# A change to a kernel

A Trainium2 kernel in raw Bass. Each change is traced through the code before it is run; then its result is given, and at the end why.

## The inputs

The reference program's inputs, by name, type and shape:

~~~text
L0_attn_x: float32 [4, 256, 256]
L0_attn_Wq: float32 [256, 256]
L0_attn_bq: float32 [256]
L0_attn_Wk: float32 [256, 256]
L0_attn_bk: float32 [256]
L0_attn_Wv: float32 [256, 256]
L0_attn_bv: float32 [256]
L0_attn_Wo: float32 [256, 256]
L0_attn_bo: float32 [256]
L0_ffn_router_weight: float32 [64, 256]
L0_ffn_gate_up_proj: float32 [64, 256, 192]
L0_ffn_down_proj: float32 [64, 96, 256]
L0_c: float32 [4, 256]
L0_wmod: float32 [256, 1536]
~~~

## The kernel

This version passes the check below. Parts that the changes do not touch are left out, as marked.

~~~python
import concourse.bass as bass
from concourse import mybir
from contextlib import ExitStack
def adaln_moe_program(nc, x, wqkvT, bias, woT, routerT, gate_up, down, cond, wmod,
                      rope, consts, token_ids, token_row, out):
    FP32, BF16, FP16 = mybir.dt.float32, mybir.dt.bfloat16, mybir.dt.float16
    I32, U32, FP32R = mybir.dt.int32, mybir.dt.uint32, mybir.dt.float32r
    ACT, ALU, AX = mybir.ActivationFunctionType, mybir.AluOpType, mybir.AxisListType
    B, S, H = x.shape
    P = 128
    TPB = S // P
    HC = H // P
    NH = 16
    D = H // NH
    E, _, GU = gate_up.shape
    I = GU // 2
    K = 8
    CAP = 128
    TOK = B * S
    SLOTS = E * CAP
    ROW = H + 4
    NACC = 3
    RING = 16
    SPREAD = tuple(range(8, 58, 7))
    OWN = SPREAD + tuple(range(E - 4, E))
    ADDED = tuple(e for e in range(E) if e not in OWN)
    NADD = len(ADDED)
    NPICK = len(OWN)
    NSPREAD = len(SPREAD)
    QUARTER = TOK // 4
    LOW_BITS = 12
    CUTS = 4
    ACCROWS = TOK + CAP
    EW = HC * (GU + 1) + H
    EARLY = 32
    GRP = 8
    SCALE = 1.0 / float(D) ** 0.5
    EPS = 1e-5
    FAR = -3.0e38
    BIGSLOT = 2 * SLOTS
    BEHIND = (6, 7)
    SCATTERED = K * (B * TPB - 1) - len(BEHIND)
    slot_rows = nc.dram_tensor("slot_rows", [SLOTS, ROW], FP32, kind="Internal").ap()
    sums = [nc.dram_tensor(f"sum{a}", [ACCROWS, H], FP32, kind="Internal").ap() for a in range(NACC)]
    mod_dram = nc.dram_tensor("mod_rows", [B, 2 * H], FP32, kind="Internal").ap()
    ctx = ExitStack()
    with ctx:
        def sb(name, shape, dt=FP32):
            return ctx.enter_context(nc.sbuf_tensor(name, shape, dt))
        def sem(name):
            return ctx.enter_context(nc.semaphore(name))
# ... lines 52 to 62 left out
        NXE = 8
# ... lines 64 to 90 left out
        SC = TPB * S - P
        scratch = region(arena, EARLY * EW, E * EW)
        last_probs = scratch([3, 512])
        v_aug = scratch([TPB, NH, 32])
        qT = scratch([NH // 2, S], FP16)
        last_att = scratch([512])
        att_tok = scratch([TPB, H])
# ... lines 98 to 110 left out
        rope1 = scratch([TPB, 2 * H])
        q_split = scratch([TPB, NH, 4, D], FP16)
        k_split = scratch([TPB, NH, 4, D], FP16)
        wqkv_sb = scratch([HC, 3 * H])
        AFTER_PV = 5
        AFTER_O = 8
        AFTER_RESIDUAL = 11
        AFTER_QK = 19
        ANYTIME = 28
        at = EARLY * EW + 3 * 512 + TPB * NH * 32
        before = region(arena, at, at + NH * S // 4)
        bias_p = before([3, P], BF16, parts=4 * H // P)
        at += NH * S // 4 + 512
        before = region(arena, at, at + TPB * H)
        bias_f = before([2, P], parts=4 * H // P)
        at += TPB * H + 2 * HC * S + HC * H + 3 * H
        before = region(arena, at, at + 2 * 4 * SC)
        wmod_sb = before([HC, 6 * H])
        early = region(stage, 0, stage.shape[1])
        rope_sb = sb("rope_sb", [P, TPB, 2, D])
        kz = sb("kz", [P, NH, S], FP16)
        kz_part = [kz[:, 2 * n:2 * n + 2, :].bitcast(FP32).rearrange("p a d -> p (a d)") for n in range(8)]
        ye_ring = [ye_more[:, n, :] for n in range(5)] + kz_part[4:8] + kz_part[0:4]
        ye_ring += [rows[:, t, 0:H] for t in range(TPB)] + [zero_row[:, 0:H]]
        sent = early([2, TPB, ROW])
        sent_idx = early([2, TPB, K], U32)
        rows2 = early([TPB, ROW])
        slot_idx2 = early([TPB, K], U32)
        ident16 = early([P], FP16)
        identb = early([P], BF16)
        maskb = early([P], BF16)
        maskTb = early([P], BF16)
        prefixb = early([P], BF16)
        onesb = sb("onesb", [P, P], BF16)[:, :]
        pickb = early([NH, P], BF16)
        ones3 = early([P], BF16, parts=3)
        bias3 = early([4 * H], BF16, parts=3)
        condT = sb("condT", [P, 4, HC, B])
        modT = sb("modT", [P, 4, B])
        modT2 = sb("modT2", [P, 4, B])
        stats = sb("stats", [P, B * TPB, 6])
        mv1 = sb("mv1", [P, B * TPB, 2])
        neg_mean = sb("neg_mean", [P, B * TPB])
        dump = h2T
        rs1 = sb("rs1", [P, 4, B * TPB])
        mv2 = sb("mv2", [P, TPB, 2])
        rs2 = sb("rs2", [P, 4, TPB])
        rmax = sb("rmax", [P, TPB, NH])
        negr = early([TPB, NH])
        neg2 = early([TPB, P // NH, NH], BF16)
        negT = early([S], BF16)
        rden = sb("rden", [P, TPB, NH])
        logit = early([TPB, E])
        logit_rep = early([TPB, E])
        top8 = sb("top8", [P, TPB, K])
        exp8 = sb("exp8", [P, TPB, K])
        sum8 = sb("sum8", [P, TPB])
        sel = early([TPB, E], BF16)
        seen = early([TPB + 1, E], BF16)
        code = early([2, TPB, E])
        code8 = sb("code8", [P, TPB, K])
        slot_idx = sb("slot_idx", [P, TPB, K], U32)
        bank = [ctx.enter_context(nc.psum_tensor(f"bank{i}", [P, 512], FP32)) for i in range(8)]
        bank16 = [b[:, :].bitcast(FP16) for b in bank]
        bankb = [b[:, :].bitcast(BF16) for b in bank]
        s_c = sem("consts_loaded")
        s_rt = sem("rope_and_tokens_loaded")
        s_m = sem("wmod_loaded")
        s_x0 = sem("first_x_loaded")
        s_x = sem("x_loaded")
        s_w2 = sem("wo_and_router_loaded")
        s_w = sem("attn_weights_loaded")
        s_bias = sem("bias_loaded")
# ... lines 184 to 220 left out
        a_kT = sem("kT_ready")
        p_s1 = sem("scores_for_max")
        v_max = sem("max_taken")
        v_neg = sem("neg_max_split")
        p_negT = sem("neg_max_T")
        a_negT = sem("neg_max_T_ready")
# ... lines 227 to 232 left out
        p_attT = sem("attT_in_bank")
        a_attT = sem("attT_ready")
# ... lines 235 to 294 left out
        def picked(n, c0, c1):
            return own[n][:, c0:c1]
        def own_high(n):
            return own[n][:, TOK:TOK + H]
        def own_low(n):
            return own[n][:, TOK + H:TOK + 2 * H]
        def sum_of(i):
            return i % NACC
        def adds_before(i, a):
            return sum(1 for n in range(i) if sum_of(n) == a)
        fold_order = sorted(range(NACC), key=lambda a: max(i for i in range(NADD) if sum_of(i) == a))
        whole = fold_order[0]
        def late_bank(b, t):
            return bank[b + t][:, 0:H] if b == B - 1 else bank[b][:, t * H:(t + 1) * H]
        ALL = range(TPB)
        chunks = [(g, 0, 4, 0) for g in range(4)] + [(g, i0, 2, 1) for g in range(4) for i0 in (0, 2)]
        def back_bank(what, alt):
            return bank[{"attT": (6, 3), "o": (7, 1, 0), "h2T": (0, 2), "router": (7, 1)}[what][alt]]
        def probs_last(n):
            return last_probs[:, n % 3, :]
        def tiles(ts):
            return slice(ts[0], ts[-1] + 1)
        def own_rows(b):
            return isinstance(b, int) and b == B - 2
        def rows_of(b):
            return rows2 if own_rows(b) else rows
        def slots_of(b):
            return slot_idx2 if own_rows(b) else slot_idx
        def wait_rows_free(eng, b):
            eng.wait_ge(g_free, (1, 2, 1, 3)[b] if isinstance(b, int) else b + 1)
        def router_column(k, e0, e1):
            c = k * (GU + 1) + GU
            return expert_w[:, e0:e1, c:c + 1]
        def router_entries(k, e0, e1):
            return router_sb[:, k, e0:e1].rearrange("p (e o) -> p e o", o=1)
        r2 = rope2.rearrange("p (t h) -> p t h", t=TPB)
        def rope_part(t, n):
            return (rope1[:, t, n * H:(n + 1) * H].rearrange("p (h o d) -> p h o d", h=NH, o=1)
                    .broadcast_to([P, NH, 2, D]))
        block = ctx.enter_context(nc.Block())
        def linker(eng, chain):
            n = [0]
            def link(ins):
                n[0] += 1
                ins.then_inc(chain, 1)
                eng.wait_ge(chain, n[0])
            def clear():
                eng.sem_clear(chain)
                n[0] = 0
            return link, clear
# ... lines 345 to 364 left out
            def load_experts(e0, n, s):
                some = bass.ds(e0, n)
                for k in range(HC):
                    sp.dma_start(expert_w[:, some, k * (GU + 1):k * (GU + 1) + GU],
                                 gate_up[some, k * P:(k + 1) * P, :].rearrange("e p f -> p e f")).then_inc(s, 16)
                sp.dma_start(expert_w[0:I, some, HC * (GU + 1):EW],
                             down[some, :, :].rearrange("e i h -> i e h")).then_inc(s, 16)
            sp.wait_ge(s_zero, 1)
            def fill_slots(n):
                sp.dma_start(slot_rows[n * 1024:(n + 1) * 1024, :].rearrange("(e c) r -> c e r", c=CAP),
                             zero_row[:, None, :].broadcast_to([P, 8, ROW])).then_inc(s_fill, 16)
# ... lines 376 to 400 left out
            def load_slots(i, j, first):
                e = GRP * i + j
                if not first:
                    sp.wait_ge(v_meta, e - GRP + 1)
                    sp.wait_ge(p_xeT, e - GRP + 1)
                sp.dma_start(xe[:, j, :], slot_rows.rearrange("(e c) r -> c e r", c=CAP)[:, e, :]).then_inc(xe_ld[j], 16)
# ... lines 407 to 413 left out
            def load_eight(i):
                for j in range(GRP):
                    load_slots(i, j, False)
# ... lines 417 to 437 left out
        def _(pool):
# ... lines 439 to 450 left out
            def fresh_rows(b):
                r = rows_of(b)
                nc.gpsimd.memset(r[:, :, H + 3:H + 4], 0.0)
                return nc.gpsimd.tensor_copy(r[:, :, H + 2:H + 3].bitcast(I32),
                                             tok[:, TPB * b:TPB * (b + 1)].rearrange("p (t o) -> p t o", o=1))
# ... lines 456 to 467 left out
            nc.gpsimd.tensor_copy(prefixb, cst[:, 3 * P:4 * P])
            nc.gpsimd.tensor_copy(pickb[:, :, :], cst[:, 4 * P:4 * P + NH, None].broadcast_to([P, NH, P])).then_inc(g_csts, 1)
            pool.wait_ge(s_w2, 32)
            for k in range(HC):
                nc.gpsimd.tensor_copy(router_column(k, 0, EARLY), router_entries(k, 0, EARLY)).then_inc(g_rcol, 1)
            pool.wait_ge(s_fill, 16 * (8 + NACC))
            def beside_last_attention(n):
                c = B - 1
                if n in (4, 5, 6, 7, 8, 9):
                    pool.wait_ge(p_s2, 12 * c + 1 + n)
                elif n == 10:
                    pool.wait_ge(p_pv, 4 * c + 8)
                elif n == 12:
                    pool.wait_ge(p_attT, B + 1)
                elif n == 14:
                    pool.wait_ge(p_o, B + 1)
# ... lines 484 to 512 left out
            def scatter(b):
# ... lines 514 to 522 left out
                for t in range(TPB):
                    pool.wait_ge(v_slot, TPB * b + t + 1)
                    for k in range(K):
                        if b < B - 2:
                            beside(b, K * t + k)
                        elif b == B - 2:
                            beside_last_attention(K * t + k)
                        pool.indirect_dma_start(
                            slot_rows, bass.IndirectOffsetOnAxis(ap=idx[:, t, k:k + 1], axis=0),
                            src[:, t, :], None, bounds_check=last_slot,
                            oob_is_err=False).then_inc(g_scat, 16)
                        if b < B - 2 and (t, k) == (0, 0):
                            fresh_rows((1, B - 1)[b]).then_inc(g_free, 1)
            def scatter_last(t, k, signal):
                pool.indirect_dma_start(
                    slot_rows, bass.IndirectOffsetOnAxis(ap=slots_of(B - 1)[:, t, k:k + 1], axis=0),
                    rows_of(B - 1)[:, t, :], None, bounds_check=last_slot, oob_is_err=False).then_inc(signal, 16)
# ... lines 540 to 544 left out
            for k in range(K):
                if k not in BEHIND:
                    scatter_last(0, k, g_scat)
            pool.wait_ge(a_rows, B + 1)
# ... lines 549 to 553 left out
            def add_expert(i, e):
                a = sum_of(i)
                pool.wait_ge(v_ye, e + 1)
                where = bass.IndirectOffsetOnAxis(ap=meta[:, 2, e:e + 1].bitcast(U32), axis=0)
                if adds_before(i, a):
                    pool.wait_ge(added[a], 16 * adds_before(i, a))
                    pool.indirect_dma_start(sums[a], where, ye_ring[i % RING], None,
                                            compute_op=ALU.add).then_inc(added[a], 16)
                else:
                    pool.indirect_dma_start(sums[a], where, ye_ring[i % RING], None).then_inc(added[a], 16)
# ... lines 564 to 566 left out
        def _(act):
# ... lines 568 to 571 left out
            def rstd_guess(rs):
                link(nc.scalar.activation(rs[:, 1, :], rs[:, 0, :], ACT.Ln))
                return nc.scalar.activation(rs[:, 2, :], rs[:, 1, :], ACT.Exp, scale=-0.5)
            act.wait_ge(v_var1, 1)
            rstd_guess(rs1[:, :, 0:TPB]).then_inc(a_rs1, 1)
            act.wait_ge(v_modT, 1)
            def front(it):
                act.wait_ge(p_xnT, it + 1)
                for k in range(HC):
                    nc.scalar.activation(h1T[:, k, :], bank[3][:, k * S:(k + 1) * S], ACT.Identity,
                                         bias=modT[:, k, bass.ts(it, 1)], scale=modT[:, 2 + k, bass.ts(it, 1)]).then_inc(a_h1T, 1)
            def high(it, t):
                act.wait_ge(v_rope, TPB * it + t + 1)
                nc.scalar.activation(q_split[:, t, :, 0:2, :], rope_part(t, 0), ACT.Copy).then_inc(a_hi, 1)
                nc.scalar.activation(k_split[:, t, :, 0::2, :], rope_part(t, 1), ACT.Copy).then_inc(a_hi, 1)
            def softmax(b, it):
                n = 0
                for g in range(4):
                    if g >= 2:
                        act.wait_ge(p_pv, 4 * b + g - 1)
                    for part in range(3):
                        act.wait_ge(p_s2, 12 * b + n + 1)
                        dst = probT[:, g % 2, part * 512:(part + 1) * 512]
                        nc.scalar.activation(dst, bank[4 + n % 3][:, :], ACT.Exp, scale=SCALE).then_inc(a_exp, 1)
                        n += 1
                    if it is not None and g in (1, 2):
                        high(it, g - 1)
                    if g >= 2:
                        half = g - 2
                        act.wait_ge(p_pv, 4 * b + 2 * half + 2)
                        nc.scalar.activation(att_sb[:, half, :], bank[7][:, :], ACT.Copy).then_inc(a_att, 1)
            def v_copy(it):
                act.wait_ge(p_v, TPB * (it + 1))
                nc.scalar.activation(v_aug[:, :, :, 0:D], bank[3][:, :].rearrange("p (t h d) -> p t h d", t=TPB, h=NH),
                                     ACT.Copy).then_inc(a_vaug, 1)
            def k_copy(it, t):
                act.wait_ge(p_qkT, 4 * it + 2 * t + 2)
                src = bank16[(0, 3)[t]].rearrange("p (g q) -> p g q", q=P)
                for half in range(2):
                    r = slice(64 * half, 64 * half + 64)
                    nc.scalar.activation(kz[r, half::2, t * P:(t + 1) * P], src[r, :, :], ACT.Copy).then_inc(a_kT, 1)
            def att_copy(ts, n, alt):
                act.wait_ge(p_attT, n)
                q = slice(ts[0] * P, (ts[-1] + 1) * P)
                nc.scalar.activation(attT[:, :, q], back_bank("attT", alt)[:, :].rearrange("p (k q) -> p k q", k=HC)[:, :, q],
                                     ACT.Copy).then_inc(a_attT, 1)
            def rstd(ts, n):
                act.wait_ge(v_x2, n)
                rstd_guess(rs2[:, :, tiles(ts)]).then_inc(a_rs2, 1)
            def h2_normalise(b, ts, n):
                act.wait_ge(v_nm, n)
                for t in ts:
                    nc.scalar.activation(r2[:, t, :], x_sb[:, TPB * b + t, :], ACT.Identity, bias=rs2[:, 1, t:t + 1],
                                         scale=rs2[:, 3, t:t + 1]).then_inc(a_xn2, 1)
            def h2_copy(b, ts, n, alt):
                act.wait_ge(p_h2T, n)
                q = slice(ts[0] * P, (ts[-1] + 1) * P)
                for k in range(HC):
                    src = back_bank("h2T", alt)[:, k * S:(k + 1) * S]
                    nc.scalar.activation(h2T[:, k, q], src[:, q], ACT.Identity, bias=modT2[:, k, bass.ds(b, 1)],
                                         scale=modT2[:, HC + k, bass.ds(b, 1)]).then_inc(a_h2T, 1)
            def rows_copy(b, ts, n, alt):
                act.wait_ge(p_rows, n)
                wait_rows_free(act, b)
                src = back_bank("h2T", alt)[:, :].rearrange("p (t h) -> p t h", t=TPB)
                nc.scalar.activation(rows_of(b)[:, tiles(ts), 0:H], src[:, tiles(ts), :], ACT.Copy).then_inc(a_rows, 1)
            def exp_sums(b, ts, n):
                act.wait_ge(v_top, n)
                for t in ts:
                    nc.scalar.activation(exp8[:, t, :], top8[:, t, :], ACT.Exp, bias=rows_of(b)[:, t, H:H + 1],
                                         accum_out=sum8[:, t:t + 1]).then_inc(a_sum, 1)
            def negs(it):
                act.wait_ge(p_negT, it + 1)
                nc.scalar.activation(negT, bankb[0][:, 0:S], ACT.Copy).then_inc(a_negT, 1)
            def statistics(n0, n1):
                for n in range(n0, n1):
                    link(nc.scalar.activation(dump[:, n % TPB, :], x_sb[:, n, :], ACT.Identity, scale=1.0 / H,
                                              accum_out=mv1[:, n, 0:1]))
                link(nc.scalar.activation(neg_mean[:, n0:n1], mv1[:, n0:n1, 0], ACT.Copy, scale=-1.0 / float(H) ** 0.5))
                for n in range(n0, n1):
                    last = nc.scalar.activation(dump[:, n % TPB, :], x_sb[:, n, :], ACT.Square, scale=1.0 / float(H) ** 0.5,
                                                bias=neg_mean[:, n:n + 1], accum_out=mv1[:, n, 1:2])
                    if n < n1 - 1:
                        link(last)
                last.then_inc(a_stat, 1)
# ... lines 657 to 660 left out
            rstd_guess(rs1[:, :, TPB:2 * TPB]).then_inc(a_rs1, 1)
            high(0, 0)
            high(0, 1)
            act.wait_ge(g_csts, 1)
            v_copy(0)
# ... lines 666 to 674 left out
            def last_exp(n):
                if n >= 3:
                    act.wait_ge(p_pv, 4 * (B - 1) + (n - 2 if n < 8 else 5 + (n - 7) // 2))
                act.wait_ge(p_s2, 12 * (B - 1) + n + 1)
                nc.scalar.activation(probs_last(n), bank[1 + n % 2 if n < 4 else 4 + n % 3][:, :], ACT.Exp,
                                     scale=SCALE).then_inc(a_exp, 1)
            def last_att_copy(t):
                act.wait_ge(p_pv, 4 * (B - 1) + 4 * (t + 1))
                if t:
                    act.wait_ge(p_attq, TPB * (B - 1) + t)
                nc.scalar.activation(last_att, bank[(3, 2)[t]][:, :], ACT.Copy).then_inc(a_att, 1)
            def last_negs(t):
                act.wait_ge(p_negT, B + t)
                q = slice(t * P, (t + 1) * P)
                nc.scalar.activation(negT[:, q], bankb[(3, 0)[t]][:, q], ACT.Copy).then_inc(a_negT, 1)
# ... lines 690 to 762 left out
            def high_of_own(n):
                act.wait_ge(v_cut, n + 1)
                nc.scalar.activation(own_high(n), own_cut[:, n % CUTS, :], ACT.Copy).then_inc(a_high, 1)
# ... lines 766 to 772 left out
        def _(pe):
            mm = nc.tensor.matmul
            def keep_warm(n, idle=bank[0]):
                for _ in range(n):
                    mm(idle[:, :], onesb, onesb[:, None, :].broadcast_to([P, 4, P]), start=True, stop=True)
# ... lines 778 to 787 left out
            def mod_columns(n0, n1):
                pe.wait_ge(s_m, 16)
                for n in range(n0, n1):
                    c = (n - 4 + HC) % (4 * HC)
                    for k in range(HC):
                        last = mm(bank[7][:, c * B:(c + 1) * B], wmod_sb[:, k, n * P:(n + 1) * P], condT[:, 3, k, :],
                                  start=k == 0, stop=k == HC - 1)
                last.then_inc(p_mod, 1)
            def mod_transpose():
                pe.wait_ge(v_mod, 1)
                nc.tensor.transpose(bank[7][0:B * 2 * HC, P:2 * P], gates.rearrange("p b n -> p (b n)"),
                                    ident).then_inc(p_modR, 1)
            def front(it):
                if not isinstance(it, int) or it > 0:
                    pe.wait_ge(a_kT, 2 * TPB * it)
                pe.wait_ge(v_xn, it + 1)
                for t in range(TPB):
                    for k in range(HC):
                        last = nc.tensor.transpose(bank[3][:, k * S + t * P:k * S + (t + 1) * P],
                                                   xn[:, t, k * P:(k + 1) * P], ident)
                last.then_inc(p_xnT, 1)
            def qkv(it, t, what=(0, 1)):
                pe.wait_ge(a_h1T, HC * (it + 1))
                for n in what:
                    dst, c0, c1 = ((bank[1 + t][:, :], 0, 2 * H), (bank[3][:, t * H:(t + 1) * H], 2 * H, 3 * H))[n]
                    for k in range(HC):
                        mm(dst, h1T[:, k, t * P:(t + 1) * P], wqkv_sb[:, k, c0:c1], start=k == 0, stop=False)
                    if isinstance(it, int) and it == 0 and t == 0:
                        pe.wait_ge(s_b3, 48)
                    mm(dst, ones3, bias3[:, c0:c1], start=False, stop=True).then_inc((p_qkv, p_v)[n], 1)
            def split_transposes(it, t):
                pe.wait_ge(v_split, TPB * it + t + 1)
                if t == 1:
                    pe.wait_ge(a_vaug, it + 1)
                for src, bk in ((q_split, (1, 2)[t]), (k_split, (0, 3)[t])):
                    flat = src[:, t, :, :, :].rearrange("p h a c -> p (h a c)")
                    for g in range(NH // 2):
                        last = nc.tensor.transpose(bank16[bk][:, g * P:(g + 1) * P], flat[:, g * P:(g + 1) * P], ident16)
                    last.then_inc(p_qkT, 1)
            def scores_for_max(it, n0, n1, b):
                for n in range(n0, n1):
                    g, i0, nh, qt = chunks[n]
                    if n in (0, 4):
                        pe.wait_ge(v_qT, TPB * it + qt + 1)
                        pe.wait_ge(a_kT, 2 * (TPB * it + qt + 1))
                    heads = groups[g][i0:i0 + nh]
                    bk = bank[4 + n % 3]
                    if n >= 3:
                        pe.wait_ge(v_max, 12 * it + n - 2)
                    w = (qt + 1) * P
                    view = bk[:, 0:len(heads) * w].rearrange("p (h k) -> p h k", k=w)
                    mm(view[:, :, w - P:w], identb, maskb[:, None, :].broadcast_to([P, len(heads), P]),
                       start=True, stop=False, skip_group_check=True)
                    for i, h in enumerate(heads):
                        last = mm(view[:, i, :], qT[:, h // 2, qt * P:(qt + 1) * P], kz[:, h, 0:w],
                                  start=False, stop=i == len(heads) - 1, skip_group_check=True)
                    last.then_inc(p_s1, 1)
            def neg_transposes(it):
                pe.wait_ge(v_neg, it + 1)
                if not isinstance(it, int) or it > 0:
                    pe.wait_ge(a_rows, it)
                for t in range(TPB):
                    last = nc.tensor.transpose(bankb[0][:, t * P:(t + 1) * P],
                                               neg2[:, t, :, :].rearrange("p c h -> p (c h)"), identb)
                last.then_inc(p_negT, 1)
# ... lines 853 to 888 left out
            def att_transposes(b):
                pe.wait_ge(a_att, 2 * b + 2)
                for t in range(TPB):
                    for g in range(4):
                        last = nc.tensor.transpose(bank[4 + t][:, g * P:(g + 1) * P],
                                                   att_sb[:, g // 2, (g % 2) * S + t * P:(g % 2) * S + (t + 1) * P], ident)
                    last.then_inc(p_attq, 1)
            def out_transposes(b, ts, alt):
                for t in ts:
                    pe.wait_ge(v_att, TPB * b + t + 1)
                    for k in range(HC):
                        last = nc.tensor.transpose(back_bank("attT", alt)[:, k * S + t * P:k * S + (t + 1) * P],
                                                   att_tok[:, t, k * P:(k + 1) * P], ident)
                last.then_inc(p_attT, 1)
            def o_proj(ts, n, alt, signal=p_o):
                pe.wait_ge(a_attT, n)
                for t in ts:
                    dst = back_bank("o", alt)[:, t * H:(t + 1) * H]
                    for k in range(HC):
                        mm(dst, attT[:, k, t * P:(t + 1) * P], wo_sb[:, k, :], start=k == 0, stop=False)
                    last = mm(dst, ones3, bias3[:, 3 * H:4 * H], start=False, stop=True)
                last.then_inc(signal, 1)
            def h2_transposes(b, ts, n, alt):
                for t in ts:
                    pe.wait_ge(a_xn2, TPB * b + t + 1)
                    for k in range(HC):
                        last = nc.tensor.transpose(back_bank("h2T", alt)[:, k * S + t * P:k * S + (t + 1) * P],
                                                   r2[:, t, k * P:(k + 1) * P], ident)
                last.then_inc(p_h2T, 1)
            def rows_transposes(ts, alt):
                for t in ts:
                    for k in range(HC):
                        last = nc.tensor.transpose(back_bank("h2T", alt)[:, t * H + k * P:t * H + (k + 1) * P],
                                                   h2T[:, k, t * P:(t + 1) * P], ident)
                last.then_inc(p_rows, 1)
            def router(ts, n, alt):
                pe.wait_ge(a_h2T, HC * n)
                for t in ts:
                    for k in range(HC):
                        last = mm(back_bank("router", alt)[:, t * E:(t + 1) * E], h2T[:, k, t * P:(t + 1) * P],
                                  router_sb[:, k, :], start=k == 0, stop=k == HC - 1)
                last.then_inc(p_log, 1)
            def ranks(ts, n, alt):
                pe.wait_ge(v_sel, n)
                for t in ts:
                    dst = back_bank("router", alt)[:, 256 + t * E:256 + (t + 1) * E]
                    mm(dst, prefixb, sel[:, t, :], start=True, stop=False)
                    last = mm(dst, onesb, seen[:, t, :], start=False, stop=True)
                last.then_inc(p_cum, 1)
            def one_round(it):
                b = it - 1
                attend(b)
                split_transposes(it, 0)
                att_transposes(b)
                split_transposes(it, 1)
                out_transposes(b, ALL, 0)
                scores_for_max(it, 0, 2, b)
                o_proj((0,), it, 2, p_o_front)
                o_proj((1,), it, 0)
                front(it + 1)
                scores_for_max(it, 2, 5, b)
                qkv(it + 1, 0, (0,))
                scores_for_max(it, 5, 6, b)
                qkv(it + 1, 0, (1,))
                scores_for_max(it, 6, 7, b)
                h2_transposes(b, ALL, it, 0)
                scores_for_max(it, 7, 9, b)
                router(ALL, it, 0)
                rows_transposes(ALL, 0)
                scores_for_max(it, 9, 11, b)
                qkv(it + 1, 1, (0,))
                ranks(ALL, it, 0)
                scores_for_max(it, 11, 12, b)
                qkv(it + 1, 1, (1,))
                neg_transposes(it)
            def last_scores(n):
                g, t, kt = (n, 0, 0) if n < 4 else ((n - 4) // 2, 1, n % 2)
                if 2 <= n < 4:
                    pe.wait_ge(a_exp, 12 * (B - 1) + n - 1)
                elif n >= 7:
                    pe.wait_ge(a_exp, 12 * (B - 1) + n - 2)
                view = bank[1 + n % 2 if n < 4 else 4 + n % 3][:, :].rearrange("p (h q) -> p h q", q=P)
                if t == kt:
                    mm(view, identb, maskTb[:, None, :].broadcast_to([P, 4, P]),
                       start=True, stop=False, skip_group_check=True)
                for i, h in enumerate(groups[g]):
                    mm(view[:, i, :], kz[:, h, kt * P:(kt + 1) * P], qT[:, h // 2, t * P:(t + 1) * P],
                       start=t != kt and i == 0, stop=False, skip_group_check=True)
                    last = mm(view[:, i, :], pickb[:, h, :], negT[:, t * P:(t + 1) * P],
                              start=False, stop=i == 3, skip_group_check=True)
                last.then_inc(p_s2, 1)
            def last_values(t, g):
                pe.wait_ge(a_exp, 12 * (B - 1) + (g + 1 if t == 0 else 2 * g + 6))
                for kt in range(t + 1):
                    slot = probs_last(g if t == 0 else 4 + 2 * g + kt)
                    for i, h in enumerate(groups[g]):
                        last = mm(bank[(3, 2)[t]][32 * i:32 * i + 32, g * P:(g + 1) * P], v_aug[:, kt, h, :],
                                  slot[:, i * P:(i + 1) * P], start=kt == 0, stop=kt == t, skip_group_check=True)
                last.then_inc(p_pv, 1)
            def last_att_transposes(t):
                pe.wait_ge(a_att, 2 * (B - 1) + t + 1)
                for g in range(4):
                    last = nc.tensor.transpose(bank[(1, 5)[t]][:, g * P:(g + 1) * P],
                                               last_att[:, g * P:(g + 1) * P], ident)
                last.then_inc(p_attq, 1)
            def last_neg_transposes(t):
                pe.wait_ge(v_neg, B + t)
                if t == 1:
                    pe.wait_ge(a_rows, B - 1)
                nc.tensor.transpose(bankb[(3, 0)[t]][:, t * P:(t + 1) * P],
                                    neg2[:, t, :, :].rearrange("p c h -> p (c h)"), identb).then_inc(p_negT, 1)
            def last_round():
                it, b = B - 1, B - 2
# ... lines 1002 to 1005 left out
                out_transposes(b, ALL, 0)
                scores_for_max(it, 0, 2, b)
                o_proj((0,), it, 0, p_o_front)
                o_proj((1,), it, 1)
                scores_for_max(it, 2, 5, b)
                keep_warm(6)
                scores_for_max(it, 5, 7, b)
                h2_transposes(b, ALL, it, 0)
                scores_for_max(it, 7, 8, b)
                last_neg_transposes(0)
                router(ALL, it, 0)
                scores_for_max(it, 8, 9, b)
                pe.wait_ge(a_negT, B)
                last_scores(0)
                last_scores(1)
                rows_transposes(ALL, 0)
                scores_for_max(it, 9, 10, b)
                ranks(ALL, it, 0)
                last_scores(2)
# ... lines 1025 to 1177 left out
        def _(dve):
            link, clear = linker(dve, vch)
            V = nc.vector
            V.memset(onesb, 1.0).then_inc(v_ones, 1)
            dve.wait_ge(a_tanh, 1)
            link(V.scalar_tensor_tensor(condT[:, 2, :, :], condT[:, 1, :, :], 1.0, condT[:, 0, :, :], ALU.add, ALU.mult))
            V.tensor_scalar(condT[:, 3, :, :], condT[:, 2, :, :], 0.5, None, ALU.mult).then_inc(v_silu, 1)
            def statistics(n0, n1):
                for n in range(n0, n1):
                    link(V.bn_stats(stats[:, n, :], x_sb[:, n, :]))
                for n in range(n0, n1):
                    link(V.bn_aggr(mv1[:, n, :], stats[:, n, :]))
                V.tensor_scalar(rs1[:, 0, n0:n1], mv1[:, n0:n1, 1], EPS, None, ALU.add).then_inc(v_var1, 1)
            def refine(rs):
                link(V.scalar_tensor_tensor(rs[:, 1, :], rs[:, 2, :], -0.5, rs[:, 2, :], ALU.mult, ALU.mult))
                link(V.tensor_tensor(rs[:, 1, :], rs[:, 1, :], rs[:, 0, :], ALU.mult))
                link(V.scalar_tensor_tensor(rs[:, 3, :], rs[:, 1, :], 1.5, rs[:, 2, :], ALU.add, ALU.mult))
            dve.wait_ge(s_x0, 16)
            statistics(0, TPB)
            dve.wait_ge(a_rs1, 1)
            refine(rs1[:, :, 0:TPB])
            def modulation_front():
                dve.wait_ge(p_modT, 1)
                modv = bank[4][:, 0:4 * B].rearrange("p (n b) -> p n b", b=B)
                link(V.tensor_copy(modT[:, 0:2, :], modv[:, 0:2, :]))
                V.tensor_scalar(modT[:, 2:4, :], modv[:, 2:4, :], 1.0, None, ALU.add).then_inc(v_modT, 1)
            def modulation_columns():
                dve.wait_ge(p_mod, 2)
                cols = bank[7][:, 0:B * 4 * HC].rearrange("p (n b) -> p n b", b=B)
                link(V.tensor_copy(modT2[:, 0:HC, :], cols[:, 2 * HC:3 * HC, :]))
                link(V.tensor_scalar(modT2[:, HC:2 * HC, :], cols[:, 3 * HC:4 * HC, :], 1.0, None, ALU.add))
                g = gates
                link(V.tensor_copy(g, bank[7][:, 0:B * 2 * HC].rearrange("p (n b) -> p b n", b=B)))
                link(V.tensor_scalar(mod_t[:, 0, :, :], g, 0.0, 2.0, ALU.is_ge, ALU.mult))
                link(V.tensor_scalar(mod_t[:, 0, :, :], mod_t[:, 0, :, :], 1.0, None, ALU.subtract))
                link(V.scalar_tensor_tensor(mod_t[:, 1, :, :], g, -1.0, g, ALU.mult, ALU.max))
                V.scalar_tensor_tensor(g, mod_t[:, 1, :, :], 0.25, mod_t[:, 0, :, :], ALU.max,
                                       ALU.mult).then_inc(v_mod, 1)
            def normalise(it):
                for t in range(TPB):
                    n = TPB * it + t
                    ins = V.tensor_scalar(xn[:, t, :], x_sb[:, n, :], mv1[:, n, 0:1], rs1[:, 3, bass.ts(n, 1)],
                                          ALU.subtract, ALU.mult)
                    if t == TPB - 1:
                        ins.then_inc(v_xn, 1)
                    else:
                        link(ins)
            def rope_tile(it, t):
                dve.wait_ge(p_qkv, TPB * it + t + 1)
                qk = bank[1 + t][:, :]
                pairs = qk.rearrange("p (m i two) -> p m i two", i=D // 2, two=2)
                r2 = rope2.rearrange("p (m i two) -> p m i two", i=D // 2, two=2)
                heads = 2 * NH
                cos = rope_sb[:, t, 0, None, :].broadcast_to([P, heads, D])
                sin = rope_sb[:, t, 1, :].rearrange("p (i two) -> p i two", two=2)
                link(V.tensor_tensor(rope1[:, t, :].rearrange("p (m d) -> p m d", d=D),
                                     qk.rearrange("p (m d) -> p m d", d=D), cos, ALU.mult))
                for o in range(2):
                    link(V.tensor_tensor(r2[:, :, :, o], pairs[:, :, :, 1 - o],
                                         sin[:, None, :, o].broadcast_to([P, heads, D // 2]), ALU.mult))
                V.tensor_tensor(rope1[:, t, :], rope1[:, t, :], rope2, ALU.add).then_inc(v_rope, 1)
                dve.wait_ge(v_rope, TPB * it + t + 1)
            def low(it, t):
                dve.wait_ge(a_hi, 2 * (TPB * it + t + 1))
                link(V.tensor_tensor(q_split[:, t, :, 2:4, :], rope_part(t, 0), q_split[:, t, :, 0:2, :], ALU.subtract))
                V.tensor_tensor(k_split[:, t, :, 1::2, :], rope_part(t, 1), k_split[:, t, :, 0::2, :],
                                ALU.subtract).then_inc(v_split, 1)
            def q_copy(it, t):
                dve.wait_ge(p_qkT, 4 * it + 2 * t + 1)
                src = bank16[(1, 2)[t]].rearrange("p (g q) -> p g q", q=P)
                V.tensor_copy(qT[:, :, t * P:(t + 1) * P], src).then_inc(v_qT, 1)
            def maxima(it, n0, n1):
                for n in range(n0, n1):
                    g, i0, nh, qt = chunks[n]
                    par, half = g // 2, g % 2
                    dve.wait_ge(p_s1, 12 * it + n + 1)
                    w = (qt + 1) * P
                    src = bank[4 + n % 3][:, 0:nh * w].rearrange("p (h k) -> p h k", k=w)
                    h0 = par + 8 * half + 2 * i0
                    V.tensor_reduce(rmax[:, qt, h0:h0 + 2 * nh - 1:2], src, AX.X, ALU.max).then_inc(v_max, 1)
            def split_maxima(it, ts=range(TPB)):
                dve.wait_ge(v_max, 12 * it + (12 if ts[-1] else 4))
                a = slice(ts[0], ts[-1] + 1)
                link(V.tensor_scalar(negr[:, a, :], rmax[:, a, :], -1.0, None, ALU.mult))
                link(V.tensor_copy(neg2[:, a, 0, :], negr[:, a, :]))
                V.tensor_tensor(neg2[:, a, 1, :], negr[:, a, :], neg2[:, a, 0, :], ALU.subtract).then_inc(v_neg, 1)
            def attention_out(b, ts, banks):
                for t in ts:
                    dve.wait_ge(p_attq, TPB * b + t + 1)
                    src = bank[banks[t]][:, :].rearrange("p (m c) -> p m c", c=32)
                    link(V.reciprocal(rden[:, t, :], src[:, :, D]))
                    dst = att_tok[:, t, :].rearrange("p (m par d) -> p par m d", par=2, d=D)
                    V.tensor_tensor(dst, src[:, :, 0:D].rearrange("p (par m) d -> p par m d", par=2),
                                    rden[:, t, :].rearrange("p (par m o) -> p par m o", par=2, o=1).broadcast_to([P, 2, NH // 2, D]),
                                    ALU.mult).then_inc(v_att, 1)
            def residual(b, ts, n, alt):
                dve.wait_ge(p_o, n)
                dve.wait_ge(s_mb, 48)
                for_all = tiles(ts)
                xb = x_sb[:, bass.ds(TPB * b + ts[0], len(ts)), :]
                link(V.tensor_tensor(r2[:, for_all, :], back_bank("o", alt)[:, :].rearrange("p (t h) -> p t h", t=TPB)[:, for_all, :],
                                     mrow(b, ts), ALU.mult))
                link(V.tensor_tensor(xb, xb, r2[:, for_all, :], ALU.add))
                for t in ts:
                    link(V.bn_stats(stats[:, t, :], x_sb[:, TPB * b + t, :]))
                for t in ts:
                    link(V.bn_aggr(mv2[:, t, :], stats[:, t, :]))
                V.tensor_scalar(rs2[:, 0, for_all], mv2[:, for_all, 1], EPS, None, ALU.add).then_inc(v_x2, 1)
            def residual_by_tile(b, n, banks):
                dve.wait_ge(s_mb, 48)
                for t, done in ((0, p_o_front), (1, p_o)):
                    dve.wait_ge(done, n)
                    xt = x_sb[:, bass.ds(TPB * b + t, 1), :]
                    rt = r2[:, t:t + 1, :]
                    ot = back_bank("o", banks[t])[:, t * H:(t + 1) * H].rearrange("p (t h) -> p t h", t=1)
                    link(V.tensor_tensor(rt, ot, gaB[:, bass.ds(b, 1), :], ALU.mult))
                    link(V.tensor_tensor(xt, xt, rt, ALU.add))
                    link(V.bn_stats(stats[:, t, :], x_sb[:, TPB * b + t, :]))
                for t in ALL:
                    link(V.bn_aggr(mv2[:, t, :], stats[:, t, :]))
                V.tensor_scalar(rs2[:, 0, :], mv2[:, :, 1], EPS, None, ALU.add).then_inc(v_x2, 1)
            def finish_rstd(ts, n):
                a = tiles(ts)
                dve.wait_ge(a_rs2, n)
                refine(rs2[:, :, a])
                V.scalar_tensor_tensor(rs2[:, 1, a], mv2[:, a, 0], -1.0, rs2[:, 3, a], ALU.mult, ALU.mult).then_inc(v_nm, 1)
            def picks(b, ts, n, alt):
                a = tiles(ts)
                wait_rows_free(dve, b)
                dve.wait_ge(p_log, n)
                lg = back_bank("router", alt)[:, 0:TPB * E].rearrange("p (t e) -> p t e", t=TPB)
                if not isinstance(n, int):
                    link(V.tensor_copy(logit[:, a, :], lg[:, a, :]))
                    lg = logit
                for t in ts:
                    link(V.max(top8[:, t, :], lg[:, t, :]))
                for t in ts:
                    link(V.match_replace(logit_rep[:, t, :], top8[:, t, :], lg[:, t, :], FAR))
                last = V.tensor_tensor(sel[:, a, :], lg[:, a, :], logit_rep[:, a, :], ALU.not_equal)
                if len(ts) == TPB:
                    link(last)
                    last = V.tensor_tensor(seen[:, 1, :], seen[:, 0, :], sel[:, 0, :], ALU.add)
                last.then_inc(v_sel, 1)
                V.tensor_scalar(rows_of(b)[:, a, H:H + 1], top8[:, a, 0:1], -1.0, None, ALU.mult).then_inc(v_top, 1)
                dve.wait_ge(v_sel, n)
                if ts == (0,):
                    link(V.tensor_tensor(seen[:, 1, :], seen[:, 0, :], sel[:, 0, :], ALU.add))
                base = cst[:, None, 4 * P + NH:4 * P + NH + E].broadcast_to([P, len(ts), E])
                link(V.tensor_tensor(code[:, 1, a, :], sel[:, a, :], base, ALU.mult))
            def slots(b, ts, n, alt):
                a = tiles(ts)
                dve.wait_ge(p_cum, n)
                rank = back_bank("router", alt)[:, 256:256 + TPB * E].rearrange("p (t e) -> p t e", t=TPB)[:, a, :]
                link(V.scalar_tensor_tensor(code[:, 0, a, :], rank, -1.0, code[:, 1, a, :], ALU.mult, ALU.add))
                V.scalar_tensor_tensor(code[:, 0, a, :], rank, float(CAP), code[:, 0, a, :], ALU.is_le, ALU.mult).then_inc(v_rank, 1)
                dve.wait_ge(v_rank, n + 1)
                if len(ts) == TPB:
                    link(V.tensor_tensor(seen[:, 0, :], seen[:, TPB - 1, :], sel[:, TPB - 1, :], ALU.add))
                for t in ts:
                    link(V.max(code8[:, t, :], code[:, 0, t, :]))
                dve.wait_ge(a_sum, TPB * b + ts[-1] + 1)
                link(V.reciprocal(rows_of(b)[:, a, H + 1], sum8[:, a]))
                for t in ts:
                    V.tensor_scalar(slots_of(b)[:, t, :], code8[:, t, :], -1.0, float(BIGSLOT), ALU.mult, ALU.add).then_inc(v_slot, 1)
            def n_chain():
                return chain_count[0]
            chain_count = [0]
            plain_link, plain_clear = link, clear
            def link(ins):
                chain_count[0] += 1
                plain_link(ins)
            def clear():
                chain_count[0] = 0
                plain_clear()
            def mrow(b, ts):
                ga = last_ga if isinstance(b, int) and b == B - 1 else gaB[:, bass.ts(b, 1), :]
                return ga.broadcast_to([P, len(ts), H])
            normalise(0)
            modulation_front()
            V.memset(seen[:, :, :], 0.0).then_inc(v_rank, 1)
            dve.wait_ge(v_rank, 1)
            link(V.memset(neg2[:, :, :, :], 0.0))
            dve.wait_ge(s_x, 16)
            statistics(TPB, 2 * TPB)
            dve.wait_ge(s_c, 16)
            dve.wait_ge(s_rt, 32)
            rope_tile(0, 0)
            rope_tile(0, 1)
            low(0, 0)
            low(0, 1)
            q_copy(0, 0)
            dve.wait_ge(a_rs1, 2)
            refine(rs1[:, :, TPB:2 * TPB])
            normalise(1)
            q_copy(0, 1)
            maxima(0, 0, 4)
            modulation_columns()
            dve.wait_ge(a_stat, 2)
            V.tensor_scalar(rs1[:, 0, 2 * TPB:], mv1[:, 2 * TPB:, 1], EPS, None, ALU.add).then_inc(v_var1, 1)
            maxima(0, 4, 12)
            split_maxima(0)
            dve.wait_ge(a_rs1, 3)
            refine(rs1[:, :, 2 * TPB:])
            def one_round(it):
                b = it - 1
                rope_tile(it, 0)
                rope_tile(it, 1)
                low(it, 0)
                low(it, 1)
                normalise(it + 1)
                q_copy(it, 0)
                attention_out(b, ALL, (4, 5))
                q_copy(it, 1)
                maxima(it, 0, 2)
                residual_by_tile(b, it, (2, 0))
                maxima(it, 2, 3)
                finish_rstd(ALL, it)
                maxima(it, 3, 9)
                picks(b, ALL, it, 0)
                maxima(it, 9, 12)
                split_maxima(it)
                slots(b, ALL, it, 0)
            def last_joined_round():
                it, b = B - 1, B - 2
                rope_tile(it, 0)
                rope_tile(it, 1)
                low(it, 0)
                low(it, 1)
                q_copy(it, 0)
                attention_out(b, ALL, (4, 5))
                q_copy(it, 1)
                maxima(it, 0, 2)
                residual_by_tile(b, it, (0, 1))
                maxima(it, 2, 3)
                finish_rstd(ALL, it)
                maxima(it, 3, 4)
                split_maxima(it, (0,))
                maxima(it, 4, 7)
                picks(b, ALL, it, 0)
                slots(b, ALL, it, 0)
                maxima(it, 7, 12)
                split_maxima(it, (1,))
            with dve.Fori(1, B - 1) as it:
                clear()
# ... lines 1422 to 1437 left out
            def expert_steps(s):
                j, first, last_ = s % GRP, s < GRP, s >= E
                if not last_:
                    dve.wait_ge(xe_ld[j], 16 * (s // GRP) + 16)
                    V.tensor_copy(meta[:, 0:3, s:s + 1],
                                  xe[:, j, H:H + 3].rearrange("p (c o) -> p c o", o=1)).then_inc(v_meta, 1)
                if not (first and j < 1) and not (last_ and j > 0):
                    q = (j - 1) % GRP
                    gu = bank[2 + q % 2]
                    dve.wait_ge(a_w, s)
                    if not (first and j < 3):
                        dve.wait_ge(p_hidT, s - 2)
                    link(V.scalar_tensor_tensor(hid0[:, q % 2, :], tanhg[:, q % 2, :], 1.0, gu[:, 0:I], ALU.add, ALU.mult))
                    V.scalar_tensor_tensor(hid[:, q % 2, :], hid0[:, q % 2, :], 0.5, gu[:, I:GU],
                                           ALU.mult, ALU.mult).then_inc(v_hid, 1)
                if not (first and j < 3):
                    e, q = s - 3, (j - 3) % GRP
                    dve.wait_ge(p_ye, e + 1)
# ... lines 1456 to 1464 left out
                    V.tensor_scalar(dst, bank[6 + q % 2][:, 0:H], gatew[:, q:q + 1], meta[:, 1, e:e + 1],
                                    ALU.mult, ALU.mult).then_inc(v_ye, 1)
            def token_of_slot(n):
                e = OWN[n]
                dve.wait_ge(v_meta, e + 1)
                link(V.tensor_copy(token_f[:, n:n + 1], meta[:, 2, e:e + 1].bitcast(I32)))
            def pick_tokens(n, c0, c1):
                if n == 0:
                    dve.wait_ge(s_tr, 64)
                V.tensor_scalar(picked(n, c0, c1), token_sb[:, c0:c1], token_f[:, n:n + 1], None,
                                ALU.is_equal).then_inc(v_pick, (c1 - c0) // QUARTER)
            def cut_of_own(n):
                dve.wait_ge(v_ye, OWN[n] + 1)
                if n >= CUTS:
                    dve.wait_ge(a_high, n - CUTS + 1)
                V.tensor_tensor(own_cut[:, n % CUTS, :].bitcast(I32), own_ye[:, n % CUTS, :].bitcast(I32),
                                mask.broadcast_to([P, H]), ALU.bitwise_and).then_inc(v_cut, 1)
            def low_of_own(n):
                dve.wait_ge(v_cut, n + 1)
                V.tensor_tensor(own_low(n), own_ye[:, n % CUTS, :], own_cut[:, n % CUTS, :],
                                ALU.subtract).then_inc(v_low, 1)
            link(V.memset(mask, -(1 << LOW_BITS)))
            for s in range(E + 3):
# ... lines 1488 to 1505 left out
            def add_sum(b, a):
                dve.wait_ge(sum_ld[a][b], 16)
                return V.tensor_tensor(part[:, whole, b, :, :], part[:, whole, b, :, :], part[:, a, b, :, :], ALU.add)
            def add_late(b):
                dve.wait_ge(p_late, b + 1)
                return V.tensor_tensor(part[:, whole, b, :, :], part[:, whole, b, :, :],
                                       bank[b][:, :].rearrange("p (t h) -> p t h", t=TPB), ALU.add)
            def out_rows(b):
                return x_sb[:, TPB * b:TPB * b + TPB, :]
            def gated(b):
                s0 = part[:, whole, b, :, :]
                link(V.tensor_tensor(s0, s0, gbB[:, b:b + 1, :].broadcast_to([P, TPB, H]), ALU.mult))
                return V.tensor_tensor(out_rows(b), out_rows(b), s0, ALU.add)
            def gated_late(b):
                dve.wait_ge(p_late, b + 1)
                for t in range(TPB):
                    link(V.tensor_tensor(late_t[:, t, :], late_bank(b, t), gbB[:, b, :], ALU.mult))
                return V.tensor_tensor(out_rows(b), out_rows(b), late_t[:, :, :], ALU.add)
# ... lines 1524 to 1538 left out
def kernel(**inputs):
# ... lines 1540 to 1544 left out
    B, S, H = a["attn_x"].shape
    D, P, E, CAP = 16, 128, a["ffn_router_weight"].shape[0], 128
# ... lines 1547 to 1580 left out
    args = [nc.dram_tensor(f"in_{n}", v.shape, mybir.dt.from_np(v.dtype), kind="ExternalInput").ap()
            for n, v in arrays.items()]
    args.append(nc.dram_tensor("out_y", (B, S, H), mybir.dt.float32, kind="ExternalOutput").ap())
# ... lines 1584 to 1587 left out
~~~

## The check

Each version is built for the chip and then run in the instruction-level simulator with its race detector on. The run must end, and the outputs must be finite and agree with the reference within bounds. A version can fail by a data race, a semaphore race, a deadlock, NaN or inf, wrong values, a read of memory that it has not written, or a refusal by the build. The simulator fills memory that was never written with NaN and refuses most reads of bytes that still belong to an earlier tile. The race detector takes semaphore waits and drains, with what follows from them, as order. Queue order serves between TensorE's matmuls and transposes, except in the row-tile case below; on another engine it does not order a compute instruction's write after an earlier compute instruction's read, whatever the distance. It also counts as data races, when nothing orders them, two engines on one PSUM bank and 32-partition quadrant, reads included; two matmuls from different row tiles of one tiling mode into one bank and quadrant; and two Pool instructions in which different Q7 cores both read or both write the same 16 partitions, the cores being counted from each operand's start partition. A wait on an engine's compute instruction covers its earlier compute instructions. Most reads of SBUF or PSUM bytes last written under another tensor's name are refused, padding included.

## Change 1, to the kernel above

~~~diff
--- before.py
+++ after.py
@@ -156,7 +156,6 @@
         mv2 = sb("mv2", [P, TPB, 2])
         rs2 = sb("rs2", [P, 4, TPB])
         rmax = sb("rmax", [P, TPB, NH])
-        negr = early([TPB, NH])
         neg2 = early([TPB, P // NH, NH], BF16)
         negT = early([S], BF16)
         rden = sb("rden", [P, TPB, NH])
@@ -594,8 +593,10 @@
                         dst = probT[:, g % 2, part * 512:(part + 1) * 512]
                         nc.scalar.activation(dst, bank[4 + n % 3][:, :], ACT.Exp, scale=SCALE).then_inc(a_exp, 1)
                         n += 1
-                    if it is not None and g in (1, 2):
-                        high(it, g - 1)
+                    if g == 1:
+                        high(it, 0)
+                    elif g == 3:
+                        high(it, 1)
                     if g >= 2:
                         half = g - 2
                         act.wait_ge(p_pv, 4 * b + 2 * half + 2)
@@ -942,20 +943,20 @@
                 att_transposes(b)
                 split_transposes(it, 1)
                 out_transposes(b, ALL, 0)
-                scores_for_max(it, 0, 2, b)
+                scores_for_max(it, 0, 3, b)
                 o_proj((0,), it, 2, p_o_front)
                 o_proj((1,), it, 0)
                 front(it + 1)
-                scores_for_max(it, 2, 5, b)
+                scores_for_max(it, 3, 5, b)
                 qkv(it + 1, 0, (0,))
                 scores_for_max(it, 5, 6, b)
                 qkv(it + 1, 0, (1,))
                 scores_for_max(it, 6, 7, b)
                 h2_transposes(b, ALL, it, 0)
-                scores_for_max(it, 7, 9, b)
+                scores_for_max(it, 7, 10, b)
                 router(ALL, it, 0)
                 rows_transposes(ALL, 0)
-                scores_for_max(it, 9, 11, b)
+                scores_for_max(it, 10, 11, b)
                 qkv(it + 1, 1, (0,))
                 ranks(ALL, it, 0)
                 scores_for_max(it, 11, 12, b)
@@ -1258,9 +1259,9 @@
             def split_maxima(it, ts=range(TPB)):
                 dve.wait_ge(v_max, 12 * it + (12 if ts[-1] else 4))
                 a = slice(ts[0], ts[-1] + 1)
-                link(V.tensor_scalar(negr[:, a, :], rmax[:, a, :], -1.0, None, ALU.mult))
-                link(V.tensor_copy(neg2[:, a, 0, :], negr[:, a, :]))
-                V.tensor_tensor(neg2[:, a, 1, :], negr[:, a, :], neg2[:, a, 0, :], ALU.subtract).then_inc(v_neg, 1)
+                link(V.tensor_scalar(neg2[:, a, 0, :], rmax[:, a, :], -1.0, None, ALU.mult))
+                V.scalar_tensor_tensor(neg2[:, a, 1, :], rmax[:, a, :], -1.0, neg2[:, a, 0, :],
+                                       ALU.mult, ALU.subtract).then_inc(v_neg, 1)
             def attention_out(b, ts, banks):
                 for t in ts:
                     dve.wait_ge(p_attq, TPB * b + t + 1)
@@ -1383,18 +1384,18 @@
                 rope_tile(it, 0)
                 rope_tile(it, 1)
                 low(it, 0)
+                normalise(it + 1)
                 low(it, 1)
-                normalise(it + 1)
                 q_copy(it, 0)
                 attention_out(b, ALL, (4, 5))
                 q_copy(it, 1)
-                maxima(it, 0, 2)
+                maxima(it, 0, 3)
                 residual_by_tile(b, it, (2, 0))
-                maxima(it, 2, 3)
+                maxima(it, 3, 4)
                 finish_rstd(ALL, it)
-                maxima(it, 3, 9)
+                maxima(it, 4, 10)
                 picks(b, ALL, it, 0)
-                maxima(it, 9, 12)
+                maxima(it, 10, 12)
                 split_maxima(it)
                 slots(b, ALL, it, 0)
             def last_joined_round():
~~~

### Trace

1. The diff, hunk by hunk.
 - `negr = early([TPB, NH])` goes. Later `early` regions (`neg2`, `negT`, `logit`, `sel`, `seen`, `code` and others) move down 32 fp32 elements.
 - ACT `softmax`: `high(it, 0)` stays at g == 1, `high(it, 1)` moves from g == 2 to g == 3, and the `it is not None` guard goes. Touches `a_hi`, `v_rope`, `q_split`, `k_split`.
 - PE `one_round`: score chunk 2 moves ahead of the two `o_proj` and `front(it + 1)`. Chunk 9 moves ahead of `router`. Touches banks 4 to 6, `p_s1`, `v_max`.
 - DVE `split_maxima`: three operations become two, reading `rmax` directly. Touches `neg2`, `v_neg`, `vch`.
 - DVE `one_round`: `normalise(it + 1)` moves before `low(it, 1)`. `maxima` ranges become 0-3, 3-4, 4-10, 10-12.

2. Removal of `negr`. Both printed uses are replaced. The shift is 128 bytes, so bf16 and fp32 alignment holds. `seen` and `neg2` are still initialised by memsets under the same backing tensor. Other users of `stage` fall in left-out lines and are not guessed at.

3. `split_maxima` arithmetic. `neg2[:, a, 0, :]` becomes bf16(-rmax). The second part becomes bf16(-rmax - neg2[0]), which matches the old `negr - neg2[0]`, since negation is exact. The Trainium skill page on VectorE says the pipeline flush does not make a same-engine read-after-write safe. The first write goes through `link`, which waits on the chain, so the second operation reads landed data. Both inputs and the output are full-partition SBUF, starting in quadrant 0. Legal and equal.

4. Does the unlinked last read of `rmax` meet a later writer? In the loop the next write is `maxima(it+1, 0, 3)`. Between them `slots` has `link(...)` calls whose waits cover earlier Vector instructions. In the last joined round `split_maxima(it, (0,))` reads `rmax[:, 0]`, and `maxima(it, 4, 7)` uses chunks with qt = 1, so it writes `rmax[:, 1]`: disjoint bytes.

5. ACT `high(it, 1)` at g == 3. It waits `v_rope >= 2*it + 2`, raised by `rope_tile(it, 1)`, which needs only `p_qkv` of an earlier PE stretch. For it = 1 this is `v_rope >= 4`. DVE `low(it, 1)` waits `a_hi >= 2*(2*it + 2)`, which is 8 for it = 1. PE needs the resulting `v_split` only in `split_transposes(it, ...)`, after `attend(b)`. The g == 3 exponentials depend on `p_s2` and `p_pv`, both from `attend`, whose body is left out. No printed cycle appears. The removed guard matters only for a call with None; the last printed attention uses `last_exp`, and no such call is printed.

6. `normalise(it + 1)` earlier. It overwrites `xn`, last read by `front(it)` on PE. `rope_tile(it, 1)` has already waited `p_qkv >= 2*it + 2`, incremented by matmuls issued after those transposes. The wait covers them. `v_xn` rises earlier, and `front(it + 1)` merely finds it satisfied.

7. Chunk 9 before `router`. `scores_for_max` n = 9 waits `v_max >= 12*it + 7`, met by `maxima(it, 4, 10)`, which precedes `picks`. DVE chunk 9 waits `p_s1 >= 12*it + 10`, and PE now issues that before `router`, whose `p_log` is what `picks` needs. Bank 4 + 9 % 3 = 4 is guarded by `v_max` of chunk 6. No cycle.

8. Chunks 3 to 6 against `finish_rstd`. PE n = 6 waits `v_max >= 12*it + 4`, which needs chunk 3 taken. `maxima(it, 3, 4)` stands before `finish_rstd`, and `h2_transposes` follows n = 6. PE chunk 3 comes after `front(it + 1)`, whose `v_xn` is raised at the start of the DVE round. This closes without deadlock.

9. Chunk 2 moved ahead of `o_proj`. Its bank is `bk = bank[4 + n % 3]` = bank 6. The lines just before it on PE are `out_transposes(b, ALL, 0)`, writing `back_bank("attT", 0)`. With `"attT": (6, 3)` that is bank 6 too. Who empties it? ACT `att_copy` waits `p_attT`, reads `back_bank("attT", alt)` and raises `a_attT`.

10. In the old order chunks 0 and 1 (banks 4 and 5) came first. Then `o_proj((0,), it, 2, p_o_front)` executed `pe.wait_ge(a_attT, n)` with n = it, and only then did chunk 2 overwrite bank 6. That wait was the release of bank 6.

11. What does new chunk 2 wait for, at it = 1? `n in (0, 4)` is false, and `n >= 3` is false, so it has no wait of its own. Inherited waits from chunk 0 are `v_qT >= 3` and `a_kT >= 6`. The first comes from `q_copy(1, 0)`, placed in DVE's round before `attention_out`, whose `v_att` the output transposes need, so it precedes the fill of bank 6. The second is the two copies of `k_copy(1, 0)`, which need only `p_qkT >= 6` from `split_transposes(1, 0)`. Neither names the copy of `attT`.

12. Could `a_kT >= 6` still cover `att_copy` through ACT program order? That would need ACT to place `k_copy(it, 0)` after `att_copy`. ACT's `one_round` is left out. The K transposes of tile 0 are ready before even `att_transposes`, so a K copy held until after the attention output copy would be unnatural. This is the one unseen line that could close the matter.

13. Consequence if it does not close. The mask matmul of chunk 2 has `start=True` and writes bank 6, columns 0 to 511, all quadrants, directly behind the transposes, while ACT's copy has only just been released by `p_attT`. The Trainium skill's PSUM page says TensorE writing while ScalarE reads the same bank and quadrant raises a collision, and that address differences inside the bank do not help. Here the bytes are also the same, so `attT` could receive scores. The middle and last loop trips have the same waits shifted by it.

14. Is the other bank reuse safe? `o_proj` alt 2 writes bank 0 and alt 0 writes bank 7, both still behind `a_attT`. `last_round` keeps chunks 0-1, then `o_proj`, then chunk 2, so only the looped rounds are affected.

15. Weighing. Every other hunk closes on printed waits or has no printed conflict. The moved chunk 2 loses the printed wait in `o_proj` that orders it after ACT's read of bank 6. No deadlock would come first, and the race detector would report the unordered write against the read before values are compared. The forecast is a data race on bank 6 in the first looped round, with the unseen ACT order as the remaining doubt.

Verdict before the run: it fails with a data race (chance of passing: 8 in 100).

### Result

The version failed with a data race.

~~~text
PsumBankConflict: PSUM bank conflict (core 0): Activation READ(bank6) and the earlier PE WRITE(bank6) both use PSUM bank 6, partitions 0-31, and nothing orders them: the earlier instruction is PE instruction #314 and engine Activation is only synchronized with PE instructions through #299.
Prior Instruction I-2416 :  PE Matmult out=[dt.float32@bank6_set+384:[[512, 128], [1, 128]]] in=[dt.float16@kz_set+1792:[[4096, 128], [1, 128]], dt.float16@arena_set+46976:[[82176, 128], [1, 128]]] start_tensor_calc=False stop_tensor_calc=True tile_size=(128, 128) tile_position=(0, 0)  update:S[scores_for_max]++1
Current Instruction I-984 : ACT Activation wait:S[attT_in_bank]>=R[Activation_Activation___fori_886_i_snap_889] out=[dt.float32@arena_set+25152:[[41088, 128], [1, 512]]] in=[dt.float32@bank6_set:[[512, 128], [1, 512]], 0, 1, 0] func=ActivationFunctionType.Copy  update:S[attT_ready]++1
~~~

## Trying a fix

Steps 9 to 11 found this fault. PE #314, writing `bank6_set+384` and raising `scores_for_max`, is chunk 2's last matmul. ACT's `attT_in_bank` reader knows PE only through #299. Chunk 2 must itself wait for `a_attT`; this keeps it ahead of `o_proj`.

~~~diff
--- before.py
+++ after.py
@@ -944,5 +944,7 @@
                 split_transposes(it, 1)
                 out_transposes(b, ALL, 0)
-                scores_for_max(it, 0, 3, b)
+                scores_for_max(it, 0, 2, b)
+                pe.wait_ge(a_attT, it)
+                scores_for_max(it, 2, 3, b)
                 o_proj((0,), it, 2, p_o_front)
                 o_proj((1,), it, 0)
~~~

`att_copy` raises `a_attT` when it has read bank 6, so the matmuls of chunk 2 now follow that read. The count `it` is the one `o_proj` already waits for. The copy needs only `p_attT`, raised before this wait, and DVE reaches its third maximum after `attention_out`, so no new cycle is visible. The remaining risk is a second fault in left-out code, such as the order on ACT around the moved `high(it, 1)`; it is judged small. Chance of passing: 88 in 100.

The patched version passed the check.

The run confirms that the added wait cures the race. Chunk 2 stays ahead of `o_proj` but gives up overlapping ACT's copy of bank 6. "Chunk 2 must itself wait" is too strong: standing behind `o_proj`'s wait would also order it. `last_round` keeps that order and needs no mending. That the new wait closes no cycle through ACT rested on ACT's left-out `one_round`; the passing run settles it for this check. The other hunks passed together, none tested alone, and the patched version was not run on a chip.

## Why change 1 failed

The rule is in the check and in the Trainium skill's PSUM page: two engines on one bank and quadrant need an order. Before the change, `pe.wait_ge(a_attT, n)` inside `o_proj` supplied it. A chip is exposed too: an overlap raises `PSUM_COLLISION`, and if the matmuls finish before the copy starts, `attT` receives scores. Not run on a chip.

The trace in hindsight. The forecast was right. Steps 9 to 11 decided it and hold. The recount agrees: `v_qT` 3, `a_kT` 6 and `p_qkT` 6 at it = 1, and columns 0 to 511 for chunk 2.

One phrase in step 13 is inexact: the mask matmul of chunk 2 is not directly behind the transposes, since the ten matmuls of chunks 0 and 1 stand between. That fits the message, where #314 is 15 instructions after #299, three chunks of five matmuls. Those chunks wait for nothing that orders ACT's copy, so the forecast stands. Step 13 also names a middle loop trip. The two-entry tuple `(1, B - 1)[b]`, indexed for every `b < B - 2`, allows no more than four batches, so `dve.Fori(1, B - 1)` has at most two trips and no middle one.

Step 12 rested on the unprinted ACT `one_round` and argued from what would be natural. The result settles that doubt, since nothing ordered the copy before PE #314. Step 5 leaned on the unprinted `attend` and step 2 on unseen users of `stage`. The patched version keeps both of those edits, and also the early `normalise` and chunk 9 before `router`, so the check found no fault in them together.

To carry over. When a matmul chunk is moved across other TensorE work, compute its rotating PSUM bank and check whether a wait inside the block it jumped over was what released that bank from another engine's read or write.
